# A change to a kernel

A Trainium2 kernel in Tile. Each change is traced through the code before it is run; then its result is given, and at the end why.

## The inputs

From the reference program:

~~~python
kernel_name = 'mk_gps_d1_gnn_r8_d37a01'
~~~

The reference program's inputs, by name, type and shape:

~~~text
x: float32 [6250, 256]
src: int32 [100000]
dst: int32 [100000]
L0_gnn_W_w: float32 [256, 256]
L0_gnn_W_b: float32 [256]
L0_gnn_a_w: float32 [512]
L0_gnn_a_b: float32 [1]
L0_mix_Wq: float32 [256, 256]
L0_mix_Wkv: float32 [512, 256]
L0_mix_Wproj: float32 [256, 256]
L0_mix_bproj: float32 [256]
L0_ffn_router_w: float32 [8, 256]
L0_ffn_w1: float32 [8, 256, 256]
L0_ffn_b1: float32 [8, 256]
L0_ffn_w2: float32 [8, 256, 256]
L0_ffn_b2: float32 [8, 256]
~~~

## The kernel

This version passes the check below. Parts that the changes do not touch are left out, as marked.

~~~python
import struct
from contextlib import ExitStack
import concourse.bass as bass
import concourse.tile as tile
from concourse import mybir
from concourse.masks import make_identity
from concourse._compat import with_exitstack
F32 = mybir.dt.float32
F16 = mybir.dt.float16
BF16 = mybir.dt.bfloat16
I32 = mybir.dt.int32
I16 = mybir.dt.int16
# ... lines 13 to 15 left out
AX = mybir.AxisListType
PSUM = bass.MemoryType.PSUM
DRAM = bass.MemoryType.DRAM
P = 128
N = 6250
D = 256
E = 100000
H = 8
NX = 8
NT = (N + P - 1) // P
NP = NT * P
CH = 17
CAP = CH * P
SLOTS = P * 1024
KB = 0x3C000000
PADSRC = 7000
RW = 516
RF = RW // 2
GR = 4
TILE_GROUPS = [list(range(g, min(g + GR, NT))) for g in range(0, NT, GR)]
def bits_to_float(b):
    return struct.unpack("<f", struct.pack("<I", b))[0]
def rows_of(t):
    return min(P, N - t * P)
@with_exitstack
def gps_kernel(ctx: ExitStack, tc: tile.TileContext, x, src, dst, W_w, W_b, a_w, a_b,
               Wq, Wkv, Wproj, bproj, router_w, w1, b1, w2, b2, out):
    nc = tc.nc
    V, S, G, T, SP = nc.vector, nc.scalar, nc.gpsimd, nc.tensor, nc.sync
    cpool = ctx.enter_context(tc.tile_pool(name="const", bufs=1))
    dpool = ctx.enter_context(tc.tile_pool(name="dram", bufs=1, space=DRAM))
    def const(shape, dt, name):
        return cpool.tile(shape, dt, name=name, tag=name)
    table = dpool.tile([NP, RF], F32, name="table")
    keys_d = dpool.tile([SLOTS], I32, name="keys_d")
    srcs_d = dpool.tile([SLOTS], I16, name="srcs_d")
    x2p_d = [dpool.tile([len(g) * P, D], F32, name=f"x2p_d{i}") for i, g in enumerate(TILE_GROUPS)]
    ident = const([P, P], F32, "ident")
    make_identity(nc, ident)
    ident16 = const([P, P], F16, "ident16")
    V.tensor_copy(ident16, ident)
    ones = const([P, P], F32, "ones")
    V.memset(ones, 1.0)
    ones16 = const([P, P], F16, "ones16")
    V.memset(ones16, 1.0)
    mhalf = const([P, GR], F32, "mhalf")
    V.memset(mhalf, -0.5)
    iota_sc = const([P, P, CH], F16, "iota_sc")
    G.iota(iota_sc, pattern=[[1, P], [0, CH]], base=0, channel_multiplier=0,
           allow_small_or_imprecise_dtypes=True)
    nid = const([P, NT], F32, "nid")
    G.iota(nid, pattern=[[P, NT]], base=0, channel_multiplier=1,
           allow_small_or_imprecise_dtypes=True)
    frd = const([P, NT, 2], F32, "frd")
    frm = const([P, NT, 4], BF16, "frm")
    st_i = const([1, NT + 1], I32, "st_i")
    shift = const([P, 1], F32, "shift")
    w1h = const([P, 2, NX, D], F16, "w1h")
    w1l = const([P, 2, NX, D], F16, "w1l")
    w2h = const([P, 2, NX, D], F16, "w2h")
    w2l = const([P, 2, NX, D], F16, "w2l")
    rwh = const([P, 2, NX], F16, "rwh")
    rwl = const([P, 2, NX], F16, "rwl")
    b1t = const([P, 2, NX], F32, "b1t")
    b2s = const([3 * NX, D], F16, "b2s")
    def split(hi, lo, v):
        S.copy(hi, v)
        V.tensor_tensor(lo, v, hi, op=ALU.subtract)
    with ExitStack() as pro:
        wp = pro.enter_context(tc.tile_pool(name="pro", bufs=1))
        rp = pro.enter_context(tc.tile_pool(name="prot", bufs=2))
        srt_ps = pro.enter_context(tc.tile_pool(name="srtp", bufs=1, space=PSUM))
        pps = pro.enter_context(tc.tile_pool(name="pps", bufs=1, space=PSUM))
        sI = wp.tile([125, 800], I32, name="sI")
        SP.dma_start(out=sI, in_=src.rearrange("(p c) -> p c", p=125))
        dI = wp.tile([125, 800], I32, name="dI")
        S.dma_start(out=dI, in_=dst.rearrange("(p c) -> p c", p=125))
        K0 = wp.tile([P, 1024], F32, name="K0")
        G.memset(K0, bits_to_float(KB | (PADSRC << 13)))
        V.tensor_scalar(sI, sI, 13, KB, op0=ALU.logical_shift_left, op1=ALU.bitwise_or)
        V.tensor_tensor(K0[:125, :800].bitcast(I32), sI, dI, op=ALU.bitwise_or)
        def load_T(dst_h, dst_l, w, rows):
            for r in range(0, rows, P):
                wt = rp.tile([P, D], F32, name="wt", tag="xn")
                SP.dma_start(out=wt, in_=w[r:r + P, :])
                for kc in range(2):
                    p = pps.tile([P, 512], F32, name="p_wt", tag="xt")
                    T.transpose(p[:, :P], wt[:, kc * P:(kc + 1) * P], ident)
                    if dst_l is None:
                        S.copy(dst_h[:, kc, r:r + P], p[:, :P])
                    else:
                        split(dst_h[:, kc, r:r + P], dst_l[:, kc, r:r + P], p[:, :P])
# ... lines 108 to 111 left out
        SP.dma_start(out=we[:, :, :D], in_=W_w.rearrange("(k p) o -> p k o", p=P))
        acol = wp.tile([P, 4], F32, name="acol")
        with nc.allow_non_contiguous_dma(reason="a_w by column"):
            SP.dma_start(out=acol, in_=a_w.rearrange("(j p) -> p j", p=P))
        wwt = wp.tile([P, 2, D], F32, name="wwt")
        load_T_tmp = wwt
        for r in range(2):
            for kc in range(2):
                p = pps.tile([P, 512], F32, name="p_wt", tag="xt")
                T.transpose(p[:, :P], we[:, r, kc * P:(kc + 1) * P], ident)
                S.copy(load_T_tmp[:, kc, r * P:(r + 1) * P], p[:, :P])
        for r in range(2):
            p = pps.tile([P, 512], F32, name="p_wt", tag="xt")
            for kc in range(2):
                T.matmul(p[:, :2], wwt[:, kc, r * P:(r + 1) * P], acol[:, kc::2],
                         start=(kc == 0), stop=(kc == 1))
            S.copy(we[:, r, D:], p[:, :2])
        split(weh, wel, we)
        be = wp.tile([1, NW], F32, name="be")
        SP.dma_start(out=be[:, :D], in_=W_b[None, :])
        bcol = wp.tile([P, 2], F32, name="bcol")
        ab = wp.tile([1, 1], F32, name="ab")
        with nc.allow_non_contiguous_dma(reason="bias by column"):
            SP.dma_start(out=bcol, in_=W_b.rearrange("(k p) -> p k", p=P))
            SP.dma_start(out=ab, in_=a_b[None, :])
        p = pps.tile([P, 512], F32, name="p_wt", tag="xt")
        for kc in range(2):
            T.matmul(p[0:1, :2], bcol[:, kc:kc + 1], acol[:, kc::2], start=(kc == 0), stop=(kc == 1))
        S.copy(be[:, D:], p[0:1, :2])
        V.tensor_tensor(be[:, D + 1:], be[:, D + 1:], ab, op=ALU.add)
        def bias_rows(b, w, name):
# ... lines 143 to 145 left out
            SP.dma_start(out=two[0:1, :], in_=hl[:, 0, :])
            SP.dma_start(out=two[1:2, :], in_=hl[:, 1, :])
# ... lines 148 to 158 left out
        SP.dma_start(out=bp, in_=bproj[None, :])
        bp2 = bias_rows(bp, D, "bp2")
        xT = wp.tile([P, 4, NP], F16, name="xT")
        def load_x(g):
            xt = rp.tile([P, GR, D], F32, name="xt", tag="big")
            full = [t for t in g if rows_of(t) == P]
            if full:
                n = len(full)
                SP.dma_start(out=xt[:, :n, :],
                             in_=x[full[0] * P:(full[0] + n) * P, :].rearrange("(n p) d -> p n d", p=P))
            for i, t in enumerate(g):
                r = rows_of(t)
                if r < P:
                    G.memset(xt[:, i, :], 0.0)
                    SP.dma_start(out=xt[:r, i, :], in_=x[t * P:t * P + r, :])
            return xt
        def mm3(ps, lh, w_h, w_l, last):
            k = 0
            for kc in range(2):
                for a, b in ((lh[kc], w_h), (lh[2 + kc], w_h), (lh[kc], w_l)):
                    T.matmul(ps, a, b[:, kc, :], start=(k == 0), stop=(k == 5 and last))
                    k += 1
        def elu_exp(ps):
            neg_ = rp.tile([P, D], F32, name="eneg")
            S.activation(neg_, ps, AF.Relu, scale=-1.0)
            e_ = rp.tile([P, D], F32, name="eexp")
            S.activation(e_, neg_, AF.Exp, scale=-1.0)
            return e_
        ctx_ps = pps.tile([P, 512], F32, name="ctx_ps", tag="ctx")
        def project(g):
            xt = load_x(g)
            n = len(g)
            st = rp.tile([P, GR, 6], F32, name="bst")
            mv = rp.tile([P, GR, 2], F32, name="bmv")
            rstd = rp.tile([P, GR], F32, name="rstd")
            nmr = rp.tile([P, GR], F32, name="nmr")
            for i in range(n):
                V.bn_stats(st[:, i, :], xt[:, i, :])
                V.bn_aggr(mv[:, i, :], st[:, i, :])
            G.tensor_scalar(rstd[:, :n], mv[:, :n, 1], 1e-5, None, op0=ALU.add)
            G.tensor_tensor(rstd[:, :n], rstd[:, :n], mhalf[:, :n], op=ALU.pow)
            G.tensor_tensor(nmr[:, :n], mv[:, :n, 0], rstd[:, :n], op=ALU.mult)
            G.tensor_scalar(nmr[:, :n], nmr[:, :n], -1.0, None, op0=ALU.mult)
            rt32 = rp.tile([P, GR, RF], F32, name="rt32")
            rt = rt32.bitcast(F16)
            G.memset(rt[:, :, D:D + 2], 1.0)
            for i, t in enumerate(g):
                c0 = t * P
                r = rows_of(t)
                xn = rp.tile([P, D], F32, name="xn", tag="xn")
                S.activation(xn, xt[:, i, :], AF.Identity, scale=rstd[:, i:i + 1], bias=nmr[:, i:i + 1])
                cat = rp.tile([P, 2, D], F16, name="cat", tag="cat")
                S.activation(cat[:, 0, :], xt[:, i, :], AF.Identity, scale=rstd[:, i:i + 1], bias=nmr[:, i:i + 1])
                G.tensor_tensor(cat[:, 1, :], xn, cat[:, 0, :], op=ALU.subtract)
                SP.dma_start(out=xT[:, :, c0:c0 + P], in_=cat.rearrange("p a d -> p (a d)"), transpose=True)
                lh = [xT[:, j, c0:c0 + P] for j in range(4)]
                pw = pps.tile([P, 512], F32, name="p_wh", tag="wh")
                mm3(pw[:, :NW], lh, weh, wel, False)
                T.matmul(pw[:, :NW], ones16[0:2, :], be2, start=False, stop=True)
                w32 = rp.tile([P, NW], F32, name="w32")
                S.copy(w32, pw[:, :NW])
                S.copy(rt[:, i, :D], pw[:, :D])
                G.tensor_tensor(rt[:, i, D + 4:RW], w32[:, :D], rt[:, i, :D], op=ALU.subtract)
                G.tensor_copy(frd[:, t, :], w32[:, D:])
                G.tensor_copy(rt32[:, i, P + 1:P + 2], w32[:, D:D + 1])
# ... lines 224 to 227 left out
                V.scalar_tensor_tensor(k1, pk[:, :D], 0.0, ek, op0=ALU.max, op1=ALU.add)
                v1 = rp.tile([P, D], F32, name="v1", tag="v1")
                S.copy(v1, pk[:, D:])
                for hh in range(2):
                    cs = slice(hh * P, (hh + 1) * P)
                    T.matmul(ctx_ps[:, cs], v1[:r, cs], k1[:r, cs], start=(t == 0 and hh == 0), stop=False)
                T.matmul(ctx_ps[:, 2 * P:2 * P + D], ones[:r, :], k1[:r, :], start=False, stop=(t == NT - 1))
            SP.dma_start(out=table[g[0] * P:(g[0] + n) * P, :].rearrange("(n p) w -> p n w", p=P),
                         in_=rt32[:, :n, :])
        for g in TILE_GROUPS:
            project(g)
        for dh, dl, w in ((w1h, w1l, w1), (w2h, w2l, w2)):
            for e in range(0, NX, 2):
                ws = rp.tile([P, 2, 2, D], F32, name="ws", tag="big")
                for kc in range(2):
                    SP.dma_start(out=ws[:, kc, :, :], in_=w[e:e + 2, kc * P:(kc + 1) * P, :].rearrange("e p f -> p e f"))
                G.tensor_copy(dh[:, :, e:e + 2, :], ws)
                G.tensor_tensor(dl[:, :, e:e + 2, :], ws, dh[:, :, e:e + 2, :], op=ALU.subtract)
        rws = wp.tile([NX, D], F32, name="rws")
        SP.dma_start(out=rws, in_=router_w)
        for kc in range(2):
            p = pps.tile([P, 512], F32, name="p_wt", tag="xt")
            T.transpose(p[:, :NX], rws[:, kc * P:(kc + 1) * P], ident[:NX, :NX])
            split(rwh[:, kc, :], rwl[:, kc, :], p[:, :NX])
        with nc.allow_non_contiguous_dma(reason="b1 by column"):
            for kc in range(2):
                SP.dma_start(out=b1t[:, kc, :], in_=b1[:, kc * P:(kc + 1) * P].rearrange("e p -> p e"))
        b2f = wp.tile([3 * NX, D], F32, name="b2f")
        for j in range(3):
            SP.dma_start(out=b2f[j * NX:(j + 1) * NX, :], in_=b2)
        b2h = wp.tile([3 * NX, D], F16, name="b2h")
        S.copy(b2h, b2f)
        b2l = wp.tile([3 * NX, D], F16, name="b2l")
        V.tensor_tensor(b2l, b2f, b2h, op=ALU.subtract)
        SP.dma_start(out=b2s[0:2 * NX, :], in_=b2h[0:2 * NX, :])
        SP.dma_start(out=b2s[2 * NX:, :], in_=b2l[2 * NX:, :])
        ksum = wp.tile([P, D], F32, name="ksum")
        S.copy(ksum, ctx_ps[:, 2 * P:])
        rks = wp.tile([P, D], F32, name="rks")
        V.tensor_scalar(rks, ksum, 1e-30, None, op0=ALU.max)
        V.reciprocal(rks, rks)
        ctxT = wp.tile([P, 2, P], F32, name="ctxT")
        G.memset(ctxT, 0.0)
        for hh in range(2):
            for j in range(4):
                b = slice(j * 32, (j + 1) * 32)
                c = slice(hh * P + j * 32, hh * P + (j + 1) * 32)
                V.tensor_tensor(ctxT[b, hh, b], ctx_ps[b, c], rks[b, c], op=ALU.mult)
        mph = wp.tile([P, 2, D], F16, name="mph")
        mpl = wp.tile([P, 2, D], F16, name="mpl")
        for hh in range(2):
            p = pps.tile([P, 512], F32, name="p_wt", tag="xt")
            T.matmul(p[:, :D], ctxT[:, hh, :], wpt[:, hh, :], start=True, stop=True)
            split(mph[:, hh, :], mpl[:, hh, :], p[:, :D])
        def mix(gi, g):
            n = len(g)
            xt = load_x(g)
            x2 = rp.tile([P, GR, D], F32, name="x2s")
            den = rp.tile([P, GR, H], F32, name="den")
            qks = []
            for i, t in enumerate(g):
# ... lines 289 to 293 left out
                V.scalar_tensor_tensor(q1, pq[:, :D], 0.0, eq, op0=ALU.max, op1=ALU.add)
                qk = rp.tile([P, D], F32, name="qk", bufs=GR)
                G.tensor_tensor(qk, q1, ksum, op=ALU.mult)
                V.tensor_reduce(den[:, i, :], qk.rearrange("p (h d) -> p h d", h=H), axis=AX.X, op=ALU.add)
                qks.append(qk)
            V.tensor_scalar(den[:, :n, :], den[:, :n, :], 1e-6, None, op0=ALU.max)
            V.reciprocal(den[:, :n, :], den[:, :n, :])
            for i, t in enumerate(g):
                q2 = rp.tile([P, D], F32, name="q2", tag="k1")
                G.tensor_tensor(q2.rearrange("p (h d) -> p h d", h=H), qks[i].rearrange("p (h d) -> p h d", h=H),
                                den[:, i, :].unsqueeze(2).to_broadcast([P, H, D // H]), op=ALU.mult)
                cat = rp.tile([P, 2, D], F16, name="cat", tag="cat")
                S.copy(cat[:, 0, :], q2)
                G.tensor_tensor(cat[:, 1, :], q2, cat[:, 0, :], op=ALU.subtract)
                qT = rp.tile([P, 4, P], F16, name="qT")
                SP.dma_start(out=qT, in_=cat.rearrange("p a d -> p (a d)"), transpose=True)
                po = pps.tile([P, 512], F32, name="p_o", tag="wh")
                mm3(po[:, :D], [qT[:, j, :] for j in range(4)], mph, mpl, False)
                T.matmul(po[:, :D], ones16[0:2, :], bp2, start=False, stop=True)
                V.tensor_tensor(x2[:, i, :], po[:, :D], xt[:, i, :], op=ALU.add)
            SP.dma_start(out=x2p_d[gi].rearrange("(n p) d -> p n d", p=P), in_=x2[:, :n, :])
        for gi, g in enumerate(TILE_GROUPS):
            mix(gi, g)
        with tc.high_priority():
            sgi = wp.tile([P, 8], I32, name="sgi")
            sg = wp.tile([P, 10], F32, name="sg")
            ip = wp.tile([P, 1], I32, name="ip")
            G.iota(ip, pattern=[[0, 1]], base=0, channel_multiplier=1)
            for c in range(7):
                V.tensor_scalar(sgi[:, c:c + 1], ip, c, 3, op0=ALU.logical_shift_right, op1=ALU.bitwise_and)
            V.tensor_scalar(sgi[:, 7:8], ip, 1, None, op0=ALU.bitwise_and)
            V.tensor_copy(sg[:, 0:8], sgi)
            V.tensor_scalar(sg[:, 0:7], sg[:, 0:7], -1.5, None, op0=ALU.add)
            V.tensor_tensor(sg[:, 0:7], sg[:, 0:7], sg[:, 0:7], op=ALU.mult)
            V.tensor_scalar(sg[:, 0:7], sg[:, 0:7], 1.0, None, op0=ALU.is_gt)
            V.tensor_scalar(sg[:, 0:7], sg[:, 0:7], 2.0, -1.0, op0=ALU.mult, op1=ALU.add)
            V.tensor_scalar(sg[:, 8:9], sg[:, 7:8], -2.0, 1.0, op0=ALU.mult, op1=ALU.add)
            V.tensor_scalar(sg[:, 9:10], sg[:, 7:8], 2.0, -1.0, op0=ALU.mult, op1=ALU.add)
            def neg(v, s=-1.0):
                V.tensor_scalar(v, v, s, None, op0=ALU.mult)
            def stage(d, s_, w, in_psum):
                sv = s_.rearrange("p (g two s) -> p g two s", two=2, s=w)
                dv = d.rearrange("p (g two s) -> p g two s", two=2, s=w)
                hi = sv[:, :, 1, :]
                if in_psum:
                    up = rp.tile([P, 512], F32, name="srtu")
                    uv = up.rearrange("p (g s) -> p g s", s=w)
                    S.copy(uv, hi)
                    hi = uv
                V.tensor_tensor(dv[:, :, 0, :], sv[:, :, 0, :], hi, op=ALU.min)
                V.tensor_tensor(dv[:, :, 1, :], sv[:, :, 0, :], hi, op=ALU.max)
            def swap_layout(s_):
                ps = srt_ps.tile([P, 1024], F32, name="srtp", tag="srtp")
                for j in range(8):
                    T.transpose(ps[:, j * P:(j + 1) * P], s_[:, j * P:(j + 1) * P], ident)
                return ps
            cur = rp.tile([P, 1024], F32, name="srt")
            V.tensor_copy(cur, K0)
            for k in range(1, 18):
                b = 1 << (k - 1)
                ps = False
                if k == 1:
                    neg(cur.rearrange("p (g two s) -> p g two s", two=2, s=2)[:, :, 1, :])
                elif k <= 9:
                    neg(cur.rearrange("p (g s) -> p g s", s=4 * b)[:, :, b:3 * b])
                elif k == 10:
                    neg(cur[:, :512], sg[:, 8:9])
                    neg(cur[:, 512:], sg[:, 9:10])
                else:
                    neg(cur, sg[:, k - 11:k - 10])
                if k >= 11:
                    w = 1 << (k - 11)
                    cur = swap_layout(cur)
                    ps = True
                    while w >= 1:
                        d = rp.tile([P, 1024], F32, name="srt")
                        stage(d, cur, w, ps)
                        cur, ps = d, False
                        w //= 2
                    cur = swap_layout(cur)
                    ps = True
                w = 1 << (min(k, 10) - 1)
                while w >= 1:
                    d = rp.tile([P, 1024], F32, name="srt")
                    stage(d, cur, w, ps)
                    cur, ps = d, False
                    w //= 2
            SP.dma_start(out=keys_d.rearrange("(p c) -> p c", p=P), in_=cur.bitcast(I32))
            s32 = wp.tile([P, 1024], I32, name="s32")
            V.tensor_scalar(s32, cur.bitcast(I32), 13, 0x1FFF, op0=ALU.logical_shift_right, op1=ALU.bitwise_and)
            s16 = wp.tile([P, 1024], I16, name="s16")
            V.tensor_copy(s16, s32)
            SP.dma_start(out=srcs_d.rearrange("(p c) -> p c", p=P), in_=s16)
        cnt = wp.tile([P, NT + 1], F32, name="cnt")
        negb = wp.tile([P, NT + 1], F32, name="negb")
        for t in range(NT + 1):
            G.memset(negb[:, t:t + 1], -bits_to_float(KB | (t * P << 13)) if t == 0 else
                     -bits_to_float((KB | (t * P << 13)) - 1))
        for t in range(1, NT + 1):
            sgn = rp.tile([P, 800], BF16, name="sgn")
            S.activation(sgn[:125], K0[:125, :800], AF.Sign, bias=negb[:125, t:t + 1], scale=1.0,
                         accum_out=cnt[:125, t:t + 1])
        V.memset(cnt[:, 0:1], 800.0)
        cps = pps.tile([P, 512], F32, name="cps", tag="xt")
        T.matmul(cps[0:1, :NT + 1], ones[:125, 0:1], cnt[:125, :], start=True, stop=True)
        V.tensor_scalar(st_i, cps[0:1, :NT + 1], -0.5, 0.5 * E, op0=ALU.mult, op1=ALU.add)
        V.tensor_copy(frm[:, :, 0], frd[:, :, 1])
        fra = wp.tile([P, NT], F32, name="fra")
        V.tensor_tensor(fra, frd[:, :, 1], frm[:, :, 0], op=ALU.subtract)
        V.tensor_copy(frm[:, :, 1], fra)
        V.tensor_tensor(fra, fra, frm[:, :, 1], op=ALU.subtract)
        V.tensor_copy(frm[:, :, 2], fra)
        mn = wp.tile([P, 1], F32, name="mn")
        V.tensor_reduce(mn, frd[:, :, 0], axis=AX.X, op=ALU.min)
        p = pps.tile([P, 512], F32, name="p_wt", tag="xt")
        T.transpose(p[0:1, :P], mn, ident)
        mn1 = wp.tile([1, 1], F32, name="mn1")
        V.tensor_reduce(mn1, p[0:1, :P], axis=AX.X, op=ALU.min)
        V.tensor_scalar(mn1, mn1, -1.0, 1.0, op0=ALU.mult, op1=ALU.add)
        p = pps.tile([P, 512], F32, name="p_wt", tag="xt")
        T.matmul(p[:, 0:1], ones[0:1, :], mn1, start=True, stop=True)
        V.tensor_copy(shift, p[:, 0:1])
# ... lines 416 to 629 stand in the diff
def kernel(**inputs):
    import numpy as _np
    import concourse.bacc as _bacc
    import concourse.tile as _tile
    from concourse import mybir as _mybir
    from concourse.bass_utils import run_bass_kernel_spmd as _run
    nc = _bacc.Bacc("TRN2", target_bir_lowering=False, num_devices=1)
    arrays, args = {}, []
    for name in _INS:
        a = _np.ascontiguousarray(inputs[name])
        arrays[f"in_{name}_dram"] = a
        args.append(nc.dram_tensor(f"in_{name}_dram", a.shape, _mybir.dt.from_np(a.dtype), kind="ExternalInput").ap())
    for i, (shape, dtype) in enumerate(_OUTS):
        dt = _mybir.dt.from_np(_np.dtype(dtype))
        args.append(nc.dram_tensor(f"out_{i}_dram", shape, dt, kind="ExternalOutput").ap())
    with _tile.TileContext(nc) as tc:
        gps_kernel(tc, *args)
    r = _run(nc, [arrays], core_ids=[0])
    got = tuple(r.results[0][f"out_{i}_dram"] for i in range(len(_OUTS)))
    return got[0]
~~~

## The check

Each version is built for the chip and then run in the instruction-level simulator with its race detector on. The run must end, and the outputs must be finite and agree with the reference within bounds. A version can fail by a data race, a semaphore race, a deadlock, NaN or inf, wrong values, a read of memory that it has not written, or a refusal by the build. The simulator fills memory that was never written with NaN and refuses most reads of bytes that still belong to an earlier tile. Tile gives a tile its slot at its first write; tiles of one tag take their slots in the order in which the code first writes them, while other ready work may be reordered; a deadlock over slots is found when the kernel is built. The race detector takes semaphore waits and drains, with what follows from them, as order. Queue order serves between TensorE's matmuls and transposes, except in the row-tile case below; on another engine it does not order a compute instruction's write after an earlier compute instruction's read, whatever the distance. It also counts as data races, when nothing orders them, two engines on one PSUM bank and 32-partition quadrant, reads included; two matmuls from different row tiles of one tiling mode into one bank and quadrant; and two Pool instructions in which different Q7 cores both read or both write the same 16 partitions, the cores being counted from each operand's start partition. A wait on an engine's compute instruction covers its earlier compute instructions. Most reads of SBUF or PSUM bytes last written under another tensor's name are refused, padding included.

## Change 1, to the kernel above

~~~diff
--- before.py
+++ after.py
@@ -416,214 +416,411 @@
     gp = ctx.enter_context(tc.tile_pool(name="gp", bufs=3))
     mp = ctx.enter_context(tc.tile_pool(name="mp", bufs=2))
     ps1 = ctx.enter_context(tc.tile_pool(name="ps1", bufs=1, space=PSUM))
+    nid_e = const([P, NX], F32, "nid_e")
+    G.iota(nid_e, pattern=[[1, NX]], base=0, channel_multiplier=0, allow_small_or_imprecise_dtypes=True)
+    def row(v):
+        return v.unsqueeze(1).to_broadcast([P, P, CH])
+    A = {}
+    M = {}
+    def keys(t):
+        a = A[t] = {}
+        reg = SP.value_load(st_i[0:1, t:t + 1], min_val=0, max_val=E)
+        key = mp.tile([P, CH], I32, name="key", bufs=3)
+        SP.dma_start(out=key, in_=keys_d[bass.ds(reg, CAP)].rearrange("(p c) -> p c", p=P))
+        a["srow"] = mp.tile([P, CAP], I16, name="srow", bufs=2)
+        SP.dma_start(out=a["srow"], in_=srcs_d[bass.ds(reg, CAP)].partition_broadcast(P))
+        a["x2"] = mp.tile([P, D], F32, name="x2", bufs=4)
+        SP.dma_start(out=a["x2"], in_=x2p_d[t // GR][(t % GR) * P:(t % GR + 1) * P, :])
+        a["key"] = key
+    def index(t):
+        a = A[t]
+        a["di"] = mp.tile([P, CH], I32, name="di", bufs=3)
+        V.tensor_scalar(a["di"], a["key"], 0x1FFF, None, op0=ALU.bitwise_and)
+        si = mp.tile([P, CH], I32, name="si", bufs=2)
+        V.tensor_scalar(si, a["key"], 13, 0x1FFF, op0=ALU.logical_shift_right, op1=ALU.bitwise_and)
+        a["sl"] = mp.tile([P, CH], F16, name="sl", bufs=4)
+        V.tensor_scalar(a["sl"], si, float(-t * P), None, op0=ALU.add)
     def gather(t):
-        reg = SP.value_load(st_i[0:1, t:t + 1], min_val=0, max_val=E)
-        key = mp.tile([P, CH], I32, name="key", bufs=4)
-        SP.dma_start(out=key, in_=keys_d[bass.ds(reg, CAP)].rearrange("(p c) -> p c", p=P))
-        srow = mp.tile([P, CAP], I16, name="srow", bufs=2)
-        SP.dma_start(out=srow, in_=srcs_d[bass.ds(reg, CAP)].partition_broadcast(P))
-        di = mp.tile([P, CH], I32, name="di", bufs=4)
-        V.tensor_scalar(di, key, 0x1FFF, None, op0=ALU.bitwise_and)
-        si = mp.tile([P, CH], I32, name="si", bufs=4)
-        V.tensor_scalar(si, key, 13, 0x1FFF, op0=ALU.logical_shift_right, op1=ALU.bitwise_and)
-        sl = mp.tile([P, CH], F16, name="sl", bufs=4)
-        V.tensor_scalar(sl, si, float(-t * P), None, op0=ALU.add)
-        gt = gp.tile([P, CH, RF], F32, name="gt")
+        a = A[t]
+        a["g32"] = gp.tile([P, CH, RF], F32, name="gt")
+        a["gt"] = a["g32"].bitcast(F16)
+        a["fd"] = a["g32"][:, :, P + 1]
         for c in range(CH):
-            G.indirect_dma_start(out=gt[:, c, :], out_offset=None, in_=table[:, :],
-                                 in_offset=bass.IndirectOffsetOnAxis(ap=di[:, c:c + 1], axis=0))
-        return dict(srow=srow, sl=sl, gt=gt)
-    def attend(t, g):
-        g32, sl = g["gt"], g["sl"]
-        gt = g32.bitcast(F16)
-        row = lambda v: v.unsqueeze(1).to_broadcast([P, P, CH])
-        fd = g32[:, :, P + 1]
-        oh = mp.tile([P, P, CH], F16, name="oh")
-        V.tensor_tensor(oh, iota_sc, row(sl), op=ALU.is_equal)
-        st = mp.tile([P, CAP], BF16, name="st")
-        V.tensor_scalar(st, g["srow"], nid[:, t:t + 1], None, op0=ALU.is_equal)
+            G.indirect_dma_start(out=a["g32"][:, c, :], out_offset=None, in_=table[:, :],
+                                 in_offset=bass.IndirectOffsetOnAxis(ap=a["di"][:, c:c + 1], axis=0))
+    def one_hot(t):
+        a = A[t]
+        a["oh"] = mp.tile([P, P, CH], F16, name="oh")
+        V.tensor_tensor(a["oh"], iota_sc, row(a["sl"]), op=ALU.is_equal)
+        tick()
+        a["st"] = mp.tile([P, CAP], BF16, name="st")
+        V.tensor_scalar(a["st"], a["srow"], nid[:, t:t + 1], None, op0=ALU.is_equal)
+        tick()
+    def seg_max(t):
+        a = A[t]
         fp = mp.tile([P, CH], F16, name="fp")
-        V.tensor_scalar(fp, fd, shift, None, op0=ALU.add)
+        V.tensor_scalar(fp, a["fd"], shift, None, op0=ALU.add)
+        tick()
         mm = mp.tile([P, P, CH], F16, name="mm", bufs=1)
-        V.tensor_tensor(mm, oh, row(fp), op=ALU.mult)
+        V.tensor_tensor(mm, a["oh"], row(fp), op=ALU.mult)
+        tick()
         t8 = mp.tile([P, P, 8], F16, name="t8", bufs=1)
         V.tensor_tensor(t8, mm[:, :, 0:8], mm[:, :, 8:16], op=ALU.max)
+        tick()
         V.tensor_tensor(t8[:, :, 0:4], t8[:, :, 0:4], t8[:, :, 4:8], op=ALU.max)
+        tick()
         V.tensor_tensor(t8[:, :, 0:2], t8[:, :, 0:2], t8[:, :, 2:4], op=ALU.max)
-        tm = mp.tile([P, P], F16, name="tm")
+        tick()
+        tm = a["tm"] = mp.tile([P, P], F16, name="tm")
         V.tensor_tensor(tm.unsqueeze(2), t8[:, :, 0:1], t8[:, :, 1:2], op=ALU.max)
+        tick()
         V.tensor_tensor(tm.unsqueeze(2), tm.unsqueeze(2), mm[:, :, 16:17], op=ALU.max)
-        pm = ps1.tile([P, P], F16, name="pm", tag="sm")
-        T.transpose(pm, tm, ident16)
-        mx = mp.tile([P, 2], F32, name="mx")
-        V.tensor_reduce(mx[:, 0:1], pm, axis=AX.X, op=ALU.max)
-        V.tensor_scalar(mx[:, 0:1], mx[:, 0:1], shift, frd[:, t, 1:2], op0=ALU.subtract, op1=ALU.add)
-        V.scalar_tensor_tensor(frm[:, t, 3:4], mx[:, 0:1], 0.2, mx[:, 0:1], op0=ALU.mult, op1=ALU.max)
-        pl = ps1.tile([P, CH, 4], F32, name="pl", tag="pl")
+        tick()
+    def seg_max_T(t):
+        a = A[t]
+        a["pm"] = ps1.tile([P, P], F16, name="pm", tag="sm")
+        T.transpose(a["pm"], a["tm"], ident16)
+    def seg_shift(t):
+        a = A[t]
+        mx = mp.tile([P, 1], F32, name="mx")
+        V.tensor_reduce(mx, a["pm"], axis=AX.X, op=ALU.max)
+        V.tensor_scalar(mx, mx, shift, frd[:, t, 1:2], op0=ALU.subtract, op1=ALU.add)
+        V.scalar_tensor_tensor(frm[:, t, 3:4], mx, 0.2, mx, op0=ALU.mult, op1=ALU.max)
+    def lookup(t):
+        a = A[t]
+        a["pl"] = ps1.tile([P, CH, 4], F32, name="pl", tag="pl")
         for c in range(CH):
-            T.matmul(pl[:, c, :], st[:, c:CAP:CH], frm[:, t, :], start=True, stop=True)
+            T.matmul(a["pl"][:, c, :], a["st"][:, c:CAP:CH], frm[:, t, :], start=True, stop=True)
+    def score(t):
+        a = A[t]
         z = mp.tile([P, CH], F32, name="z")
-        z3 = mp.tile([P, CH], F32, name="z3")
-        V.tensor_reduce(z, pl[:, :, 0:3], axis=AX.X, op=ALU.add)
-        V.tensor_tensor(z, z, fd, op=ALU.add)
+        V.tensor_reduce(z, a["pl"][:, :, 0:3], axis=AX.X, op=ALU.add)
+        V.tensor_tensor(z, z, a["fd"], op=ALU.add)
         V.scalar_tensor_tensor(z, z, 0.2, z, op0=ALU.mult, op1=ALU.max)
-        V.tensor_tensor(z, z, pl[:, :, 3], op=ALU.subtract)
-        S.activation(z3, z, AF.Exp)
+        V.tensor_tensor(z, z, a["pl"][:, :, 3], op=ALU.subtract)
+        a["ez"] = mp.tile([P, CH], F32, name="ez")
+        S.activation(a["ez"], z, AF.Exp)
+    def weight(t):
+        a = A[t]
         wh = mp.tile([P, CH], F16, name="wh")
-        V.tensor_copy(wh, z3)
-        wl = mp.tile([P, CH], F16, name="wl")
-        V.tensor_tensor(wl, z3, wh, op=ALU.subtract)
-        ah = mp.tile([P, P, CH], F16, name="ah")
-        V.tensor_tensor(ah, oh, row(wh), op=ALU.mult)
-        al = mp.tile([P, P, CH], F16, name="al")
-        V.tensor_tensor(al, oh, row(wl), op=ALU.mult)
-        pg = ps1.tile([P, 512], F32, name="pg", tag="pg", bufs=1)
+        V.tensor_copy(wh, a["ez"])
+        wl = mp.tile([P, CH], F32, name="wl")
+        V.tensor_tensor(wl, a["ez"], wh, op=ALU.subtract)
+        a["ah"] = mp.tile([P, P, CH], F16, name="ah", bufs=1)
+        V.tensor_tensor(a["ah"], a["oh"], row(wh), op=ALU.mult)
+        a["al"] = mp.tile([P, P, CH], F16, name="al", bufs=1)
         for c in range(CH):
-            T.matmul(pg[:, :D + 1], ah[:, :, c], gt[:, c, :D + 1], start=(c == 0), stop=False)
-            T.matmul(pg[:, :D + 1], al[:, :, c], gt[:, c, :D + 1], start=False, stop=False)
-            T.matmul(pg[:, :D], ah[:, :, c], gt[:, c, D + 4:RW], start=False, stop=(c == CH - 1))
-        rd = mp.tile([P, 1], F32, name="rd")
-        V.tensor_scalar(rd, pg[:, D:D + 1], 1e-30, None, op0=ALU.max)
-        V.reciprocal(rd, rd)
-        hp = mp.tile([P, D], F32, name="hp")
-        S.activation(hp, pg[:, :D], AF.Relu, scale=rd)
-        return hp
+            S.activation(a["al"][:, :, c], a["oh"][:, :, c], AF.Copy, scale=wl[:, c:c + 1])
+    def aggregate(t):
+        a = A[t]
+        gt = a["gt"]
+        pg = a["pg"] = ps1.tile([P, 512], F32, name="pg", tag="pg")
+        for c in range(CH):
+            T.matmul(pg[:, :D + 1], a["ah"][:, :, c], gt[:, c, :D + 1], start=(c == 0), stop=False)
+            T.matmul(pg[:, :D], a["ah"][:, :, c], gt[:, c, D + 4:RW], start=False, stop=False)
+        for c in range(CH):
+            T.matmul(pg[:, :D + 1], a["al"][:, :, c], gt[:, c, :D + 1], start=False, stop=(c == CH - 1))
     def rsqrt(v):
         w = v.shape[-1]
         yi = mp.tile([P, w], I32, name="rq_i")
         V.tensor_scalar(yi, v.bitcast(I32), 1, None, op0=ALU.logical_shift_right)
+        yield
         V.tensor_scalar(yi, yi, -1.0, float(0x5F3759DF), op0=ALU.mult, op1=ALU.add)
+        yield
         y = mp.tile([P, w], F32, name="rq_y")
         q = mp.tile([P, w], F32, name="rq_q")
         cur = yi.bitcast(F32)
         for it in range(3):
             V.tensor_tensor(q, cur, cur, op=ALU.mult)
+            yield
             V.tensor_tensor(q, q, v, op=ALU.mult)
+            yield
             V.tensor_scalar(q, q, -0.5, 1.5, op0=ALU.mult, op1=ALU.add)
+            yield
             V.tensor_tensor(v if it == 2 else y, cur, q, op=ALU.mult)
+            yield
             cur = y
-    def moe_in(gi, g, hps):
-        n = len(g)
-        x2 = mp.tile([P, GR, D], F32, name="x2")
-        SP.dma_start(out=x2[:, :n, :], in_=x2p_d[gi].rearrange("(n p) d -> p n d", p=P))
-        bst = mp.tile([P, GR, 6], F32, name="bst2")
-        mv = mp.tile([P, GR, 2], F32, name="mv2")
-        rs = mp.tile([P, GR], F32, name="rs2")
-        nm = mp.tile([P, GR], F32, name="nm2")
-        r1 = mp.tile([P, GR], F32, name="r12")
-        acc = mp.tile([P, GR, D], F32, name="acc")
-        tT = mp.tile([P, 4, GR * P], F16, name="tT")
-        th, tl = tT[:, 0:2, :], tT[:, 2:4, :]
-        lg = mp.tile([P, GR, NX], F32, name="lg")
-        for i in range(n):
-            V.tensor_tensor(x2[:, i, :], x2[:, i, :], hps[i], op=ALU.add)
-            V.bn_stats(bst[:, i, :], x2[:, i, :])
-            V.bn_aggr(mv[:, i, :], bst[:, i, :])
-            V.tensor_scalar(rs[:, i:i + 1], mv[:, i, 1:2], 1e-5, None, op0=ALU.add)
-            rsqrt(rs[:, i:i + 1])
-            V.scalar_tensor_tensor(nm[:, i:i + 1], mv[:, i, 0:1], -1.0, rs[:, i:i + 1], op0=ALU.mult, op1=ALU.mult)
-            tt = mp.tile([P, D], F32, name="tt")
-            V.tensor_scalar(tt, x2[:, i, :], rs[:, i:i + 1], nm[:, i:i + 1], op0=ALU.mult, op1=ALU.add)
-            V.tensor_scalar(r1[:, i:i + 1], rs[:, i:i + 1], 1.0, None, op0=ALU.add)
-            V.tensor_scalar(acc[:, i, :], x2[:, i, :], r1[:, i:i + 1], nm[:, i:i + 1], op0=ALU.mult, op1=ALU.add)
-            cat = mp.tile([P, 2, D], F16, name="cat2")
-            S.activation(cat[:, 0, :], x2[:, i, :], AF.Identity, scale=rs[:, i:i + 1], bias=nm[:, i:i + 1])
-            V.tensor_tensor(cat[:, 1, :], tt, cat[:, 0, :], op=ALU.subtract)
-            SP.dma_start(out=tT[:, :, i * P:(i + 1) * P], in_=cat.rearrange("p a d -> p (a d)"), transpose=True)
-            pr = ps1.tile([P, NX], F32, name="pr", tag="sm")
-            k = 0
-            for kc in range(2):
-                for a, b in ((th, rwh), (tl, rwh), (th, rwl), (tl, rwl)):
-                    T.matmul(pr, a[:, kc, i * P:(i + 1) * P], b[:, kc, :], start=(k == 0), stop=(k == 7))
-                    k += 1
-            V.tensor_copy(lg[:, i, :], pr)
+    def head(t):
+        a = A[t]
+        rd = mp.tile([P, 1], F32, name="rd")
+        V.tensor_scalar(rd, a["pg"][:, D:D + 1], 1e-30, None, op0=ALU.max)
+        V.reciprocal(rd, rd)
+        a["hp"] = mp.tile([P, D], F32, name="hp")
+        S.activation(a["hp"], a["pg"][:, :D], AF.Relu, scale=rd)
+    def norm(t):
+        a = A[t]
+        b, i = where[t]
+        if i == 0:
+            n = len(BATCH[b])
+            M[b] = dict(acc=mp.tile([P, GR, D], F32, name="acc"), tT=mp.tile([P, 4, GR * P], F16, name="tT"),
+                        lg=mp.tile([P, GR, NX], F32, name="lg"), n=n)
+        m = M[b]
+        x2 = a["x2"]
+        bst = mp.tile([P, 6], F32, name="bst2")
+        mv = mp.tile([P, 2], F32, name="mv2")
+        rs = mp.tile([P, 1], F32, name="rs2")
+        nm = mp.tile([P, 1], F32, name="nm2")
+        r1 = mp.tile([P, 1], F32, name="r12")
+        V.tensor_tensor(x2, x2, a["hp"], op=ALU.add)
+        yield
+        V.bn_stats(bst, x2)
+        yield
+        V.bn_aggr(mv, bst)
+        yield
+        V.tensor_scalar(rs, mv[:, 1:2], 1e-5, None, op0=ALU.add)
+        yield
+        yield from rsqrt(rs)
+        V.scalar_tensor_tensor(nm, mv[:, 0:1], -1.0, rs, op0=ALU.mult, op1=ALU.mult)
+        yield
+        V.tensor_scalar(r1, rs, 1.0, None, op0=ALU.add)
+        yield
+        tt = mp.tile([P, D], F32, name="tt")
+        V.tensor_scalar(tt, x2, rs, nm, op0=ALU.mult, op1=ALU.add)
+        yield
+        cat = mp.tile([P, 2, D], F16, name="cat2")
+        S.activation(cat[:, 0, :], x2, AF.Identity, scale=rs, bias=nm)
+        V.tensor_scalar(m["acc"][:, i, :], x2, r1, nm, op0=ALU.mult, op1=ALU.add)
+        yield
+        V.tensor_tensor(cat[:, 1, :], tt, cat[:, 0, :], op=ALU.subtract)
+        yield
+        SP.dma_start(out=m["tT"][:, :, i * P:(i + 1) * P], in_=cat.rearrange("p a d -> p (a d)"), transpose=True)
+        del A[t]
+    def route(t):
+        b, i = where[t]
+        m = M[b]
+        tT = m["tT"]
+        pr = ps1.tile([P, NX], F32, name="pr", tag="sm")
+        k = 0
+        for kc in range(2):
+            for j, w in ((kc, rwh), (2 + kc, rwh), (kc, rwl), (2 + kc, rwl)):
+                T.matmul(pr, tT[:, j, i * P:(i + 1) * P], w[:, kc, :], start=(k == 0), stop=(k == 7))
+                k += 1
+        V.tensor_copy(m["lg"][:, i, :], pr)
+    def choose(b):
+        m = M[b]
+        n, lg, acc = m["n"], m["lg"], m["acc"]
         m8 = mp.tile([P, GR, 8], F32, name="m8")
         ix = mp.tile([P, GR, 8], U32, name="ix")
         for i in range(n):
             V.max(m8[:, i, :], lg[:, i, :])
+            yield
             V.max_index(ix[:, i, :], m8[:, i, :], lg[:, i, :])
+            yield
         ixf = mp.tile([P, GR, 2], F32, name="ixf")
         V.tensor_copy(ixf[:, :n, :], ix[:, :n, 0:2])
+        yield
         pe_ = mp.tile([P, GR, 8], F32, name="pe_")
         V.tensor_tensor(pe_[:, :n, :], m8[:, :n, :], m8[:, :n, 0:1].to_broadcast([P, n, 8]), op=ALU.subtract)
+        yield
+        yield "exp"
         S.activation(pe_[:, :n, :], pe_[:, :n, :], AF.Exp)
+        yield
         zs = mp.tile([P, GR, 2], F32, name="zs")
         V.tensor_reduce(zs[:, :n, 0], pe_[:, :n, :], axis=AX.X, op=ALU.add)
+        yield
         V.reciprocal(zs[:, :n, 0], zs[:, :n, 0])
+        yield
         pp = mp.tile([P, GR, 2], F32, name="pp")
         V.tensor_tensor(pp[:, :n, :], pe_[:, :n, 0:2], zs[:, :n, 0:1].to_broadcast([P, n, 2]), op=ALU.mult)
+        yield
         V.tensor_tensor(zs[:, :n, 1], pp[:, :n, 0], pp[:, :n, 1], op=ALU.add)
+        yield
         V.tensor_scalar(zs[:, :n, 1], zs[:, :n, 1], 1e-12, None, op0=ALU.max)
+        yield
         V.reciprocal(zs[:, :n, 1], zs[:, :n, 1])
+        yield
         V.tensor_tensor(pp[:, :n, :], pp[:, :n, :], zs[:, :n, 1:2].to_broadcast([P, n, 2]), op=ALU.mult)
-        cw = mp.tile([P, GR, NX], F32, name="cw")
+        yield
+        cw = m["cw"] = mp.tile([P, GR, NX], F32, name="cw")
         c2 = mp.tile([P, GR, NX], F32, name="c2")
         c3 = mp.tile([P, GR, 3, NX], F16, name="c3")
         for i in range(n):
             V.tensor_scalar(cw[:, i, :], nid_e, ixf[:, i, 0:1], pp[:, i, 0:1], op0=ALU.is_equal, op1=ALU.mult)
+            yield
             V.tensor_scalar(c2[:, i, :], nid_e, ixf[:, i, 1:2], pp[:, i, 1:2], op0=ALU.is_equal, op1=ALU.mult)
+            yield
         V.tensor_tensor(cw[:, :n, :], cw[:, :n, :], c2[:, :n, :], op=ALU.add)
+        yield
         V.tensor_copy(c3[:, :n, 0, :], cw[:, :n, :])
+        yield
         V.tensor_tensor(c3[:, :n, 1, :], cw[:, :n, :], c3[:, :n, 0, :], op=ALU.subtract)
+        yield
         V.tensor_copy(c3[:, :n, 2, :], c3[:, :n, 0, :])
-        for i in range(n):
+        yield
+        m["c3"] = c3
+    def bias2(b):
+        m = M[b]
+        for i in range(m["n"]):
             pc = ps1.tile([3 * NX, P], F16, name="pc", tag="sm")
-            T.transpose(pc, c3[:, i, :, :].rearrange("p a b -> p (a b)"), ident16)
+            T.transpose(pc, m["c3"][:, i, :, :].rearrange("p a b -> p (a b)"), ident16)
             cT = mp.tile([3 * NX, P], F16, name="cT")
             S.copy(cT, pc)
             pb = ps1.tile([P, D], F32, name="pb", tag="pt")
             T.matmul(pb, cT, b2s, start=True, stop=True)
-            V.tensor_tensor(acc[:, i, :], acc[:, i, :], pb, op=ALU.add)
-        return dict(acc=acc, th=th, tl=tl, cw=cw)
-    def moe(gi, g, m):
-        n = len(g)
-        w = n * P
-        acc, th, tl, cw = m["acc"], m["th"], m["tl"], m["cw"]
-        for e in range(NX):
-            hh_, hl_ = [], []
+            V.tensor_tensor(m["acc"][:, i, :], m["acc"][:, i, :], pb, op=ALU.add)
+    def ffn1(b, e):
+        m = M[b]
+        w = m["n"] * P
+        tT = m["tT"]
+        hs = []
+        for f in range(2):
+            ph = ps1.tile([P, 512], F32, name="ph", tag="ph", bufs=2)
+            k = 0
+            for kc in range(2):
+                for wt_, j in ((w1h, kc), (w1h, 2 + kc), (w1l, kc)):
+                    T.matmul(ph[:, :w], wt_[:, kc, e, f * P:(f + 1) * P], tT[:, j, :w], start=(k == 0), stop=(k == 5))
+                    k += 1
+            h32 = mp.tile([P, GR * P], F32, name="h32")
+            S.activation(h32[:, :w], ph[:, :w], AF.Gelu, bias=b1t[:, f, e:e + 1])
+            h16 = mp.tile([P, GR * P], F16, name="h16", bufs=4)
+            S.copy(h16[:, :w], h32[:, :w])
+            hs.append((h32, h16))
+        m[("h", e)] = hs
+    def split_h(b, e):
+        m = M[b]
+        w = m["n"] * P
+        ls = []
+        for h32, h16 in m[("h", e)]:
+            l16 = mp.tile([P, GR * P], F16, name="l16", bufs=4)
+            V.tensor_tensor(l16[:, :w], h32[:, :w], h16[:, :w], op=ALU.subtract)
+            tick()
+            ls.append(l16)
+        m[("l", e)] = ls
+    def ffn2(b, e, tiles):
+        m = M[b]
+        hs, ls = m[("h", e)], m[("l", e)]
+        for i in tiles:
+            c = slice(i * P, (i + 1) * P)
+            py = ps1.tile([P, D], F32, name="py", tag="py", bufs=2)
+            m[("y", e, i)] = py
+            k = 0
             for f in range(2):
-                ph = ps1.tile([P, 512], F32, name="ph", tag="ph", bufs=2)
-                k = 0
-                for kc in range(2):
-                    for a, b in ((w1h, th), (w1h, tl), (w1l, th)):
-                        T.matmul(ph[:, :w], a[:, kc, e, f * P:(f + 1) * P], b[:, kc, :w], start=(k == 0), stop=(k == 5))
-                        k += 1
-                h32 = mp.tile([P, GR * P], F32, name="h32")
-                S.activation(h32[:, :w], ph[:, :w], AF.Gelu, bias=b1t[:, f, e:e + 1])
-                h16 = mp.tile([P, GR * P], F16, name="h16", bufs=4)
-                S.copy(h16[:, :w], h32[:, :w])
-                l16 = mp.tile([P, GR * P], F16, name="l16", bufs=4)
-                V.tensor_tensor(l16[:, :w], h32[:, :w], h16[:, :w], op=ALU.subtract)
-                hh_.append(h16)
-                hl_.append(l16)
-            for i in range(n):
-                c = slice(i * P, (i + 1) * P)
-                py = ps1.tile([P, D], F32, name="py", tag="py", bufs=2)
-                k = 0
-                for f in range(2):
-                    for a, b in ((hh_[f], w2h), (hl_[f], w2h), (hh_[f], w2l)):
-                        T.matmul(py, a[:, c], b[:, f, e, :], start=(k == 0), stop=(k == 5))
-                        k += 1
-                V.scalar_tensor_tensor(acc[:, i, :], py, cw[:, i, e:e + 1], acc[:, i, :], op0=ALU.mult, op1=ALU.add)
-        for i, t in enumerate(g):
-            r = rows_of(t)
-            SP.dma_start(out=out[t * P:t * P + r, :], in_=acc[:r, i, :])
-    nid_e = const([P, NX], F32, "nid_e")
-    G.iota(nid_e, pattern=[[1, NX]], base=0, channel_multiplier=0, allow_small_or_imprecise_dtypes=True)
-    LEAD = 2
-    pend = {t: gather(t) for t in range(LEAD)}
-    prev = None
-    for gi, g in enumerate(TILE_GROUPS):
-        hps = []
-        for t in g:
-            if t + LEAD < NT:
-                pend[t + LEAD] = gather(t + LEAD)
-            hps.append(attend(t, pend.pop(t)))
-        m = moe_in(gi, g, hps)
-        if prev is not None:
-            moe(*prev)
-        prev = (gi, g, m)
-    moe(*prev)
+                for h_, w in ((hs[f][1], w2h), (ls[f], w2h), (hs[f][1], w2l)):
+                    T.matmul(py, h_[:, c], w[:, f, e, :], start=(k == 0), stop=(k == 5))
+                    k += 1
+    def combine(b, e, tiles):
+        m = M[b]
+        acc = m["acc"]
+        for i in tiles:
+            V.scalar_tensor_tensor(acc[:, i, :], m[("y", e, i)], m["cw"][:, i, e:e + 1], acc[:, i, :],
+                                   op0=ALU.mult, op1=ALU.add)
+            tick()
+            if e == NX - 1:
+                t = BATCH[b][i]
+                r = rows_of(t)
+                SP.dma_start(out=out[t * P:t * P + r, :], in_=acc[:r, i, :])
+    sizes = [1, 2] + [4] * 11 + [1, 1]
+    BATCH = []
+    where = {}
+    for n in sizes:
+        t0 = sum(len(q) for q in BATCH)
+        BATCH.append(list(range(t0, t0 + n)))
+        for i in range(n):
+            where[t0 + i] = (len(BATCH) - 1, i)
+    assert sum(sizes) == NT
+    units = []
+    pend = None
+    chosen = None
+    chains = []
+    held = []
+    def tick(k=2):
+        for _ in range(k):
+            for c in list(chains):
+                r = next(c, "end")
+                if r == "end":
+                    chains.remove(c)
+                elif r == "exp":
+                    chains.remove(c)
+                    held.append(c)
+    def flush():
+        while chains:
+            tick()
+    def release():
+        chains.extend(held)
+        held.clear()
+    def ok(t):
+        return 0 <= t < NT
+    with tc.manual_schedule():
+        keys(0)
+        keys(1)
+        index(0)
+        index(1)
+        gather(0)
+        one_hot(0)
+        s_ = 0
+        while True:
+            s_ += 1
+            t = s_ - 1
+            h = t - 1
+            if t >= NT and h >= NT and not units and pend is None and chosen is None:
+                break
+            if ok(s_ + 1):
+                keys(s_ + 1)
+            if ok(s_):
+                gather(s_)
+            b_new, chosen = chosen, None
+            if b_new is not None and not units:
+                units += [(b_new, e) for e in range(NX)]
+                ua = None
+            else:
+                ua = units.pop(0) if units else None
+                if b_new is not None:
+                    units += [(b_new, e) for e in range(NX)]
+            ub = units.pop(0) if units else None
+            up = pend
+            n2 = list(range(M[up[0]]["n"])) if up else []
+            if ok(h):
+                head(h)
+                chains.append(norm(h))
+            if b_new is not None:
+                chains.append(choose(b_new))
+            if ua:
+                ffn1(*ua)
+            if ok(t):
+                seg_max(t)
+                seg_max_T(t)
+            if ua:
+                split_h(*ua)
+            if ok(t):
+                seg_shift(t)
+            if up:
+                ffn2(*up, n2[:2])
+                combine(*up, n2[:2])
+            if ok(t):
+                lookup(t)
+                score(t)
+            if b_new is not None:
+                while not held:
+                    tick(1)
+                release()
+                tick(1)
+            if up:
+                ffn2(*up, n2[2:])
+                combine(*up, n2[2:])
+            if ok(s_ + 1):
+                index(s_ + 1)
+            if ok(s_):
+                one_hot(s_)
+            if ok(t):
+                weight(t)
+            if ub:
+                ffn1(*ub)
+                split_h(*ub)
+            if ua:
+                na = range(M[ua[0]]["n"])
+                ffn2(*ua, na)
+                combine(*ua, na)
+            flush()
+            if b_new is not None:
+                bias2(b_new)
+            if ok(h):
+                route(h)
+                b, i = where[h]
+                if i == len(BATCH[b]) - 1:
+                    chosen = b
+            if ok(t):
+                aggregate(t)
+            pend = ub
 _INS = ["x", "src", "dst", "L0_gnn_W_w", "L0_gnn_W_b", "L0_gnn_a_w", "L0_gnn_a_b", "L0_mix_Wq", "L0_mix_Wkv",
         "L0_mix_Wproj", "L0_mix_bproj", "L0_ffn_router_w", "L0_ffn_w1", "L0_ffn_b1", "L0_ffn_w2", "L0_ffn_b2"]
 _OUTS = [((N, D), "float32")]
~~~

### Trace

1. The diff, in order.
- `gp`, `mp` and `ps1` keep their headers, with `mp` at `bufs=2`. `nid_e` moves up.
- `gather` splits into `keys`, `index` and `gather` (`key` 3, `srow` 2, `x2` 4, `di` 3, `sl` 4).
- `attend` splits into `one_hot`, `seg_max`, `seg_max_T`, `seg_shift`, `lookup`, `score`, `weight`, `aggregate` and `head`. `al` is now written by ScalarE column by column, and `wl` is F32.
- `moe_in` becomes the generator `norm`, then `route`, the generator `choose`, and `bias2`. `acc`, `tT` and `lg` are made per batch in `norm` with no `bufs` of their own.
- `moe` becomes `ffn1`, `split_h`, `ffn2` and `combine` per (batch, expert).
- A driver loop under `tc.manual_schedule()` emits these step by step, over batches of sizes 1, 2, eleven 4s, 1, 1.

2. PSUM space. Tags are `sm` 1, `pl` 1, `pg` 1, `pt` 1, `ph` 2 and `py` 2, eight banks in all. The size list sums to 1+2+44+2 = 49 = NT. Both counts fit.

3. Is the gather data ready, and are the slots free in emission order? In step s, `keys(s+1)` writes `srow(s+1)` over the slot of `srow(s-1)`, whose reader `one_hot(s-1)` was emitted in step s-1. `x2` in step s holds tiles s-2 to s+1, four slots; `x2(s-3)` was last read by `norm(s-3)` in step s-1. `gt` with 3: `gather(s)` takes the slot of `gt(s-3)`, last read by `aggregate(s-3)` in step s-2. `di(s)` comes from `index(s)` one step earlier. These counts hold in strict emission order.

4. New operands. `al` is an ACTIVATE Copy with a [P,1] F32 scale, SBUF to SBUF; the Trainium skill's page on ScalarE activation LUTs gives `func(scale * in + bias)` with a per-partition scale operand, so the form is legal. `ah` and `al` have `bufs=1`: `weight(t)` in step t+1 writes them, `aggregate(t)` at the end of that step reads them, and the next `weight` follows. All 17 columns of `al` are written before the read. `pg` starts its group once, at c == 0 with `start=True`, and its widest write covers D+1 columns, all that `head` reads. The order of the added terms changes only rounding.

5. `sm` with one bank: `pm` is written by `seg_max_T(t)` and read by `seg_shift(t)` with only `split_h` and ticks between, none touching `sm`. `pc` is copied before the next `pc`, and `pr` is copied in `route`. `h16` and `l16` with 4 hold two tiles of `up` and two of `ua`; `ub` takes the two of `up` after `ffn2(*up, n2[2:])` was emitted. These rotations are free of cycles.

6. Does `choose` see its data? `b_new` is taken one step after `route` of the last tile, so `lg` is full. `while not held: tick(1)` stops at `yield "exp"`, `release()` puts the chain back and `flush()` ends it. `m["cw"]` and `m["c3"]` exist before `bias2`. The new batch can be `ub` in that step, never `ua`, since `ua` is either None or popped before the append. `combine` for it comes a step later, with `cw` written.

7. `py` has 2 slots, but `ffn2(*ua, na)` emits up to 4 tiles before `combine`. Does tile 2 wait for something emitted later? It waits for `combine` of tile 0, on VectorE, which itself waits only for the first `py`. With order kept per engine, TensorE stalls and VectorE goes on; with one global order it would be stuck. The printed lines do not decide which, so this stays a possibility.

8. `acc` and `tT` per batch with two slots: how many batches live at once? The first steps by hand:
- s=2: h=0, `norm(0)` makes `acc(0)`; `chosen = 0`.
- s=3: h=1, `norm(1)` makes `acc(1)`; units empty, so `ua = None`, ub=(0,0).
- s=4: h=2, `chosen = 1`; ua=(0,1), ub=(0,2).
- s=5: h=3, first tile of batch 2, `norm(3)` makes `acc(2)` and `tT(2)`; ua=(0,3), ub=(0,4).
- s=6: ua=(0,5), ub=(0,6).
- s=7: ua=(0,7), ub=(1,0).
So batch 0 is finished at s=7: there `ffn1(0,7)` reads `tT(0)`, `combine` updates `acc(0)` and the output DMA reads it. The first write of `acc(2)`, `V.tensor_scalar(m["acc"][:, i, :], x2, r1, nm, ...)`, is emitted in step 5, no later than `flush()`.

9. Is that only a startup effect? Batch 2 (tiles 3 to 6) is chosen at s=8 and taken at s=9; s=9 still runs (1,3),(1,4), s=11 starts (2,0), and s=15 ends with ua=(2,7). Batch 4 begins with tile 11, so `norm(11)` is emitted at s=13. Again batches 2, 3 and 4 need three slots, and `mp` gives two. The steady rate is 8 units per 4 steps, so the lag never recovers.

10. Can the wait be met? `acc(2)` can take its slot only after every accessor of `acc(0)`, including `V.scalar_tensor_tensor(acc[:, i, :], m[("y", e, i)], ...)` for experts 5 to 7. Those are VectorE instructions emitted in steps 6 and 7, behind the `acc(2)` write on the same engine. The engine is FIFO by the Trainium skill's PSUM page ("strict FIFO" for VectorE). In the written order the write waits for instructions queued behind it. `tT(2)` adds a second cycle: its DMA waits for `ffn1(0,7)`, while `route(3)` on TensorE at s=5 precedes that matmul and needs `tT(2)`.

11. Could reordering dissolve it? Step 7's units do not need batch 2's data, so a scheduler free to move work would get through. The loop, however, runs inside `tc.manual_schedule()`, and the hand-interleaved `tick()` calls make sense only if the written order is kept. Earlier code had only two batches alive and no such block.

12. Forecast. Data, operands and banks show no fault. The first fault met is the third live `acc` and `tT` with two slots, at step 5: a slot wait on work placed behind it on the same engine, found at the build, likely on every schedule that keeps the written order. The `py` rotation is a lesser doubt. The remaining doubt is whether manual scheduling still lets VectorE work pass.

Verdict before the run: it deadlocks (chance of passing: 17 in 100).

### Result

The version deadlocked.

~~~text
DeadlockException: Deadlock detected!
Tile acc_6242 (needed by I-6348, InstTensorScalarPtr from kernel.py::582) is waiting for a slot of tag 'acc' (without tag= or offset=, a tile's tag is its name) of pool 'mp' (bufs=2); all of that tag's slots are held by acc_5351, acc_5599.
If the tiles on a line above must be live at the same time, raise bufs= for their tag or give some of them another tag.
  line 842, in kernel: with _tile.TileContext(nc) as tc:
~~~

## Trying a fix

Steps 8 to 10 found this fault: acc_6242 matches batch 2's `acc` at step 5, held off by acc_5351 and acc_5599 of batches 0 and 1, with bufs=2. The repair tried here is to supply slots for every live batch, `tT` and `cw` included, and to break step 7's `py` cycle.

~~~diff
--- before.py
+++ after.py
@@ -553,5 +553,6 @@
         if i == 0:
             n = len(BATCH[b])
-            M[b] = dict(acc=mp.tile([P, GR, D], F32, name="acc"), tT=mp.tile([P, 4, GR * P], F16, name="tT"),
+            M[b] = dict(acc=mp.tile([P, GR, D], F32, name="acc", bufs=4),
+                        tT=mp.tile([P, 4, GR * P], F16, name="tT", bufs=4),
                         lg=mp.tile([P, GR, NX], F32, name="lg"), n=n)
         m = M[b]
@@ -632,5 +633,5 @@
         V.tensor_tensor(pp[:, :n, :], pp[:, :n, :], zs[:, :n, 1:2].to_broadcast([P, n, 2]), op=ALU.mult)
         yield
-        cw = m["cw"] = mp.tile([P, GR, NX], F32, name="cw")
+        cw = m["cw"] = mp.tile([P, GR, NX], F32, name="cw", bufs=4)
         c2 = mp.tile([P, GR, NX], F32, name="c2")
         c3 = mp.tile([P, GR, 3, NX], F16, name="c3")
@@ -809,6 +810,7 @@
             if ua:
                 na = range(M[ua[0]]["n"])
-                ffn2(*ua, na)
-                combine(*ua, na)
+                for q in (na[:2], na[2:]):
+                    ffn2(*ua, q)
+                    combine(*ua, q)
             flush()
             if b_new is not None:
~~~

Three slots serve the middle. At step 50, `norm(48)` opens batch 14 while batch 11, live until step 51, and batches 12 and 13 remain: four. `cw` of batches 11 to 14 also meet at step 51. Pairs of `py` fit two banks. The added 16,640 bytes per partition, against 12,800 saved on `x2`, `ah` and `al`, should fit at roughly 191 KiB. A race or another hidden fault remains possible, but passing is likelier. Chance of passing: 80 in 100.

The patched version passed the check.

The run confirms that the deadlock is gone and the space suffices; it was not run on a chip. The patch cures the fault and keeps the pacing, giving up 16,640 bytes per partition and the four-tile run of `ffn2` ahead of `combine`. By recount the tail needs the fourth slot, but no run tried three, `cw` at two or the old `py` order alone. "step 7's `py` cycle" was only a possibility there.

## Why change 1 failed

The deciding rule comes from the message, that a tile gets no slot until a holder is released, plus the order written under `tc.manual_schedule()`, in which VectorE instructions that the holders still need come after the blocked write on VectorE. In the kernel before the change, `moe(*prev)` was emitted before the next `moe_in`, so two slots sufficed.

On a chip. The build stops while the instructions are being ordered, so no program exists and nothing reaches a chip.

The trace in hindsight. The forecast of a deadlock was right. Steps 8 and 10 decided it, and both hold. Step 9's count of three is right for the middle, but it missed the tail: at s=50 batches 11 to 14 are all live, so three slots would fall short by recount (not run).

Step 11 leaned on a guess, that `tc.manual_schedule()` keeps the written order; the result fits it. The `py` doubt of step 7 stays unsettled: the build stopped at `acc` first, and the patched version consumes `py` in pairs. The `tT` cycle of step 10 was not run by itself either.

To carry over. When a loop is re-paced under `tc.manual_schedule()`, list for each per-batch tag the step of its first write and the step of its last access, startup and tail batches included, and compare the most that are live at once with `bufs`. Where the count is higher, the build deadlocks if the release that is needed stands behind the blocked write.
